# A change to a kernel

A Trainium2 kernel in raw Bass. Each change is traced through the code before it is run; then its result is given, and at the end why.

## The inputs

From the reference program:

~~~python
kernel_name = 'mk_gps_d4_gnn_r32_3acf6d'
~~~

The reference program's inputs, by name, type and shape:

~~~text
x: float32 [3125, 256]
src: int32 [50000]
dst: int32 [50000]
edge_weight: float32 [50000]
node_vec: float32 [3125]
L0_gnn_weight: float32 [256, 256]
L0_gnn_bias: float32 [256]
L0_mix_Wq: float32 [256, 256]
L0_mix_bq: float32 [256]
L0_mix_Wk: float32 [256, 256]
L0_mix_bk: float32 [256]
L0_mix_Wv: float32 [256, 256]
L0_mix_bv: float32 [256]
L0_mix_Wo: float32 [256, 256]
L0_mix_bo: float32 [256]
L0_mix_W1: float32 [256, 1024]
L0_mix_b1: float32 [1024]
L0_mix_W2: float32 [1024, 256]
L0_mix_b2: float32 [256]
L0_mix_ln1_g: float32 [256]
L0_mix_ln1_b: float32 [256]
L0_mix_ln2_g: float32 [256]
L0_mix_ln2_b: float32 [256]
L0_ffn_Wr: float32 [256, 8]
L0_ffn_br: float32 [8]
L0_ffn_W1: float32 [8, 256, 256]
L0_ffn_b1: float32 [8, 256]
L0_ffn_g1: float32 [8, 256]
L0_ffn_be1: float32 [8, 256]
L0_ffn_m1: float32 [8, 256]
L0_ffn_v1: float32 [8, 256]
L0_ffn_W2: float32 [8, 256, 256]
L0_ffn_b2: float32 [8, 256]
L0_ffn_g2: float32 [8, 256]
L0_ffn_be2: float32 [8, 256]
L0_ffn_m2: float32 [8, 256]
L0_ffn_v2: float32 [8, 256]
L0_ffn_Wo: float32 [8, 256, 256]
L0_ffn_bo: float32 [8, 256]
L1_gnn_W1: float32 [512, 256]
L1_gnn_a_src1: float32 [1, 4, 128]
L1_gnn_a_dst1: float32 [1, 4, 128]
L1_gnn_b1: float32 [512]
L1_gnn_W2: float32 [256, 512]
L1_gnn_a_src2: float32 [1, 1, 256]
L1_gnn_a_dst2: float32 [1, 1, 256]
L1_gnn_b2: float32 [256]
L1_mix_kln_weight: float32 [8, 1, 32]
L1_mix_kln_bias: float32 [8, 1, 32]
L1_mix_vln_weight: float32 [8, 1, 32]
L1_mix_vln_bias: float32 [8, 1, 32]
L1_ffn_Wr: float32 [256, 8]
L1_ffn_W1s: float32 [256, 1024]
L1_ffn_b1s: float32 [1024]
L1_ffn_W2s: float32 [1024, 256]
L1_ffn_b2s: float32 [256]
L1_ffn_W1p: float32 [8, 256, 1024]
L1_ffn_b1p: float32 [8, 1024]
L1_ffn_W2p: float32 [8, 1024, 256]
L1_ffn_b2p: float32 [8, 256]
L2_gnn_W1: float32 [256, 256]
L2_gnn_a_src1: float32 [4, 64]
L2_gnn_a_dst1: float32 [4, 64]
L2_gnn_b1: float32 [256]
L2_gnn_W2: float32 [256, 256]
L2_gnn_a_src2: float32 [1, 256]
L2_gnn_a_dst2: float32 [1, 256]
L2_gnn_b2: float32 [256]
L2_mix_t: float32 [4]
L2_mix_w_qkv: float32 [256, 384]
L2_mix_mem_kv: float32 [2, 4, 32, 4]
L2_mix_w_out: float32 [128, 256]
L2_mix_b_out: float32 [256]
L2_mix_g_out: float32 [256]
L2_mix_g_pre: float32 [256]
L2_ffn_attention_mask: float32 [8, 1, 1, 128]
L2_ffn_wr: float32 [256, 1]
L2_ffn_br: float32 [1]
L2_ffn_w1: float32 [256, 1024]
L2_ffn_b1: float32 [1024]
L2_ffn_w2: float32 [1024, 256]
L2_ffn_b2: float32 [256]
L3_gnn_gat_w: float32 [256, 256]
L3_gnn_gat_a_src: float32 [4, 64]
L3_gnn_gat_a_tgt: float32 [4, 64]
L3_gnn_gat_b: float32 [256]
L3_gnn_ln_local_g: float32 [256]
L3_gnn_ln_local_b: float32 [256]
L3_gnn_ln_global_g: float32 [256]
L3_gnn_ln_global_b: float32 [256]
L3_gnn_ln2_g: float32 [256]
L3_gnn_ln2_b: float32 [256]
L3_gnn_in_proj_w: float32 [512, 256]
L3_gnn_conv_w: float32 [256, 4]
L3_gnn_conv_b: float32 [256]
L3_gnn_x_proj_w: float32 [48, 256]
L3_gnn_dt_proj_w: float32 [256, 16]
L3_gnn_dt_proj_b: float32 [256]
L3_gnn_A_log: float32 [256, 16]
L3_gnn_D_param: float32 [256]
L3_gnn_out_proj_w: float32 [256, 256]
L3_gnn_wl: float32 [256, 256]
L3_gnn_wg: float32 [256, 256]
L3_gnn_ff1_w: float32 [512, 256]
L3_gnn_ff1_b: float32 [512]
L3_gnn_ff2_w: float32 [256, 512]
L3_gnn_ff2_b: float32 [256]
L3_mix_Wq: float32 [256, 256]
L3_mix_Wk: float32 [256, 256]
L3_mix_Wv: float32 [256, 256]
L3_mix_Wm: float32 [256, 256]
L3_mix_W1: float32 [512, 512]
L3_mix_W2: float32 [512, 256]
L3_mix_g1: float32 [256]
L3_mix_b1: float32 [256]
L3_mix_g2: float32 [256]
L3_mix_b2: float32 [256]
L3_ffn_gate_w: float32 [256, 8]
L3_ffn_gate_b: float32 [8]
L3_ffn_w1: float32 [8, 256, 1024]
L3_ffn_b1: float32 [8, 1024]
L3_ffn_w2: float32 [8, 1024, 256]
L3_ffn_b2: float32 [8, 256]
~~~

## The kernel

This version passes the check below. Parts that the changes do not touch are left out, as marked.

~~~python
from contextlib import ExitStack
import concourse.bass as bass
from concourse import mybir
from concourse.alu_op_type import AluOpType as ALU
F32 = mybir.dt.float32
BF16 = mybir.dt.bfloat16
I32 = mybir.dt.int32
ACT = mybir.ActivationFunctionType
AX = mybir.AxisListType
ts = bass.ts
N = 3125
E = 50000
D = 256
KD = D // 128
P = 125
T = N // P
U = 5
CW = 448
NCH = 7
NC = NCH * CW
FE = -(-E // 128)
F = -(-FE // 4) * 4
# ... lines 23 to 28 stand in the diff
TT = ET // CT
NEG = -1e30
BLOCKS = 8
VECTORS = ["L0_mix_ln1_g", "L0_mix_ln1_b", "L0_mix_ln2_g", "L0_mix_ln2_b", "L0_mix_bq", "L0_mix_bo", "L2_mix_g_pre",
           "L2_mix_g_out", "L2_mix_b_out", "L3_gnn_ln_global_g", "L3_gnn_ln_global_b", "L3_gnn_ln_local_g",
           "L3_gnn_ln_local_b", "L3_gnn_ln2_g", "L3_gnn_ln2_b", "L3_gnn_dt_proj_b", "L3_gnn_conv_b", "L3_gnn_D_param",
           "L3_mix_g1", "L3_mix_b1", "L3_mix_g2", "L3_mix_b2"]
SMALL = {"L0_mix_b1": 8, "L0_mix_b2": 2, "L1_ffn_b1s": 8, "L1_ffn_b2s": 2, "L2_ffn_b1": 8, "L2_ffn_b2": 2, "L3_gnn_ff1_b": 4,
         "L3_gnn_ff2_b": 2}
BN = ["b1", "g1", "be1", "m1", "v1", "b2", "g2", "be2", "m2", "v2", "bo"]
SMALL.update({"L0_ffn_" + x: 16 for x in BN})
class Stage:
    count = 0
    def __init__(self, nc):
        self.nc = nc
        self.mem = ExitStack()
        self.sems = []
        Stage.count += 1
        self.n = Stage.count
    def sb(self, name, shape, dt=F32):
        return self.mem.enter_context(self.nc.sbuf_tensor(f"{name}_{self.n}", shape, dt))
    def sem(self, name):
        s = self.nc.alloc_semaphore(f"{name}_{self.n}")
        self.sems.append(s)
        return s
    def __enter__(self):
        return self
    def __exit__(self, *exc):
        if exc[0] is None and self.sems:
            self.nc.clear_and_free_semaphores(self.sems)
            self.nc.all_engine_barrier()
        self.mem.close()
class Chain:
    def __init__(self, eng, sem, base=0):
        self.eng, self.sem, self.base, self.n = eng, sem, base, 0
    def __call__(self, ins):
        self.n += 1
        ins.then_inc(self.sem, 1)
        self.eng.wait_ge(self.sem, self.base + self.n)
def blocks(v, n=128):
    return v.rearrange("(m p) -> p m", p=n)
def over(ap, n):
    return bass.AP(ap.tensor, ap.offset, [[0, n]] + [list(d) for d in ap.ap])
def norm_cols(nc, G, src, dst, gain=None, shift=None, add=None, unbounded=False):
    C = dst if add is None else src
    with Stage(nc) as s:
        xs, sqs = [[s.sb(f"{x}{j}", [128, CW]) for j in range(2)] for x in ("xs", "sqs")]
        sq = [s.sb(f"sq{j}", [128, KD, CW]) for j in range(2)]
        root = s.sb("root", [128, NC])
        halves, mean_done, cen_done, sq_done, sq_sums, var_done, ln_done, root_done, steps = [
            s.sem(x) for x in ("halves", "mean", "cen", "sq", "sq_sums", "var", "ln", "root", "steps")]
        PS = G.PS
        with nc.Block() as block:
            @block.gpsimd
            def _(pool):
                def half_sum(i):
                    if i >= 2:
                        pool.wait_ge(mean_done, i - 1)
                    pool.tensor_tensor(xs[i % 2][:, :], src[:, 0, ts(i, CW)], src[:, 1, ts(i, CW)], ALU.add).then_inc(halves, 1)
                half_sum(0)
                half_sum(1)
                for i in range(NCH):
                    if i >= 2:
                        pool.wait_ge(var_done, i - 1)
                    pool.wait_ge(sq_done, i + 1)
                    pool.tensor_tensor(sqs[i % 2][:, :], sq[i % 2][:, 0, :], sq[i % 2][:, 1, :], ALU.add).then_inc(sq_sums, 1)
                    if i + 2 < NCH:
                        half_sum(i + 2)
            @block.tensor
            def _(pe):
                def mean(i):
                    pe.wait_ge(halves, i + 1)
                    if i >= 4:
                        pe.wait_ge(cen_done, i - 3)
                    pe.matmul(PS[:, i % 4, 0:CW], G.mean[:, :], xs[i % 2][:, :], start=True, stop=True).then_inc(mean_done, 1)
                mean(0)
                mean(1)
                for i in range(NCH):
                    pe.wait_ge(sq_sums, i + 1)
                    if i >= 4:
# ... lines 109 to 300 left out
def rows_to_cols(nc, G, rows, M, dst, add=False):
    mo = M // 128
    with Stage(nc) as s:
        turned, out_done = [s.sem(x) for x in ("turned", "out")]
        with nc.Block() as block:
            @block.tensor
            def _(pe):
                pe.sem_inc(turned, U)
                for i in range(T // U):
                    for u in range(U):
                        pe.wait_ge(out_done, i * U + u + 1)
                        for m in range(mo):
                            mm = pe.transpose(G.PS[:, u, m * P:(m + 1) * P], rows[:, i * U + u, ts(m, 128)], G.ident[0:P, 0:P])
# ... lines 314 to 329 left out
def elu_to_cols(nc, G, rows, M, dst):
    mo = M // 128
    with Stage(nc) as s:
# ... lines 333 to 335 left out
        with nc.Block() as block:
            @block.tensor
            def _(pe):
                for t in range(T):
# ... lines 340 to 342 left out
                    for m in range(mo):
                        mm = pe.transpose(PS[:, t % 6, m * P:(m + 1) * P], rows[:, t, ts(m, 128)], G.ident[0:P, 0:P])
# ... lines 345 to 530 left out
def finish(nc, G, src, out):
    with Stage(nc) as s:
        rows = s.sb("rows", [P, T, D])
        by_row = src[:, :, 0:N].rearrange("p m (q t) -> p m q t", t=T)
        stored, turned, out_done = [s.sem(x) for x in ("stored", "turned", "out")]
        def store(eng, j):
            for i in range(j, T // U, 2):
                eng.wait_ge(out_done, (i + 1) * U)
                eng.dma_start(out.rearrange("(p t) d -> p t d", t=T)[:, i * U:(i + 1) * U, :],
                              rows[:, i * U:(i + 1) * U, :]).then_inc(stored, 16)
        with nc.Block() as block:
# ... lines 542 to 558 left out
            def _(v):
                for t in range(T):
                    v.wait_ge(turned, t + 1)
                    v.tensor_copy(rows[:, t, :], G.PS[0:P, t % 6, 0:D]).then_inc(out_done, 1)
def cols_to_rows(nc, G, src, rows, kb=KD):
    with Stage(nc) as s:
        turned, out_done = [s.sem(x) for x in ("turned", "out")]
        with nc.Block() as block:
# ... lines 567 to 576 left out
            def _(v):
                v.sem_inc(out_done, U)
                for i in range(T // U):
                    for u in range(U):
                        t = i * U + u
                        v.wait_ge(turned, U + t + 1)
                        v.tensor_copy(rows[:, ts(t, 1), :].rearrange("p a m -> p (a m)"),
# ... lines 584 to 692 left out
class Spread(Idle):
    def __init__(self, G, s, put, top, far):
        self.G, self.put, self.top, self.far = G, put, top, far
        self.rows = s.sb("token_rows", [P, T, D])
# ... lines 697 to 705 left out
    def vector_first(self, v):
        for t in range(T):
            v.wait_ge(self.turned, t + 1)
            v.tensor_copy(self.rows[:, t, :], self.G.PS[0:P, 6 + t % 2, 0:D]).then_inc(self.copied, 1)
    def gpsimd(self, pool):
        for t in range(T):
            pool.wait_ge(self.copied, t + 1)
            for a in range(self.top):
                pool.indirect_dma_start(self.far[:, :], bass.IndirectOffsetOnAxis(ap=self.put[:, t, a:a + 1], axis=0),
                                        self.rows[:, t, :], None).then_inc(self.moved, 16)
# ... lines 716 to 752 left out
def experts_ffn(nc, G, w1, b1, w2, b2, F, func, n, S, NT, tile_expert):
    MH, RB = F // 128, S // 128
    with Stage(nc) as s:
# ... lines 756 to 764 left out
        rows = lambda of, t: of[ts(t, S), :].rearrange("(a p) d -> p a d", p=128)
        expert = lambda eng, t: t if tile_expert is None else eng.value_load(tile_expert[0:1, ts(t, 1)], min_val=0, max_val=n - 1)
        with nc.Block() as block:
            @block.sync
            def _(sp):
                sp.sem_inc(freed, 2)
                for i in range(NT // 2):
                    for j in range(2):
# ... lines 773 to 775 left out
                        sp.dma_start(X[j][:, :, :], rows(G.slots, t)).then_inc(loaded[j], 16)
# ... lines 777 to 846 left out
            def _(pool):
                for i in range(NT // 2):
                    for j in range(2):
                        t = i * 2 + j
                        pool.wait_ge(y_done, 2 + (t + 1) * RB)
                        pool.dma_start(rows(G.results, t), Y[j][:, :, :]).then_inc(stored[j], 16)
# ... lines 853 to 867 left out
def routed_ffn(nc, G, I, wr, br, experts, n, top, func, S, shared=None):
# ... lines 869 to 893 left out
def bn_ffn(nc, G, I, out, n_exp=8):
# ... lines 895 to 981 left out
                    c(v.tensor_tensor(SH[:, l, :], SH[:, l, :], a("be"), ALU.add))
# ... lines 983 to 1120 left out
def outer_sums(nc, G, Kr, Vr, dst, ksum=None, kb=KD, extra=None, scale=1.0):
    with Stage(nc) as s:
        Z = s.sb("Z", [P, 128])
        S = s.sb("S", [128, kb])
# ... lines 1125 to 1209 left out
def key_value_sums(nc, G, wk, wv, bk, bv, kv, ksum):
    V0, RS = D, 4
    with Stage(nc) as s:
# ... lines 1213 to 1216 left out
        S = s.sb("S", [128, KD])
# ... lines 1218 to 1410 left out
                    pe.matmul(G.PS[:, 1, 0:HID], G.ones[:, :], tr[:, :], start=True, stop=True).then_inc(turned, 1)
                @block.scalar
                def _(act):
                    act.wait_ge(ready, 3)
                    act.activation(R[:, :, 0:HID], R[:, :, 0:HID], ACT.Exp).then_inc(exp_done, 1)
                    act.activation(K, K, ACT.Exp).then_inc(exp_done, 1)
                    act.activation(mem[:, 0, :], mem[:, 0, :], ACT.Exp).then_inc(exp_done, 1)
            outer_sums(nc, G, R[:, :, HID:2 * HID], R[:, :, 2 * HID:3 * HID], ctxm, sums, kb=1,
                       extra=(mem[:, 0, :], mem[:, 1, :]))
            def divide(c, v):
                c(v.tensor_reduce(part[:, :], sums[:, 0, :], AX.X, ALU.max))
                c(v.reciprocal(part[:, :], part[:, :]))
                c(v.tensor_scalar(ctxm[:, 0, :], ctxm[:, 0, :], part[:, 0:1], None, ALU.mult))
                c(v.memset(q[:, :, N:NC], 0.0))
            vec_steps(nc, divide)
            rows_to_cols(nc, G, R[:, :, 0:HID], HID, q)
        attend_cols(nc, G, q, ctxm, None, q, kb=1)
        y = xr
        dense_cols(nc, G, q, 1, p("w_out"), KD, y, bias=G.vec("L2_mix_b_out"))
        rms_cols(nc, G, y, G.xT, G.vec("L2_mix_g_out"), add=G.xT)
        add_cols(nc, flat3(G.xT), flat3(G.xn))
def mix3(nc, G, I):
    p = lambda n: I["L3_mix_" + n]
    with Stage(nc) as s:
        q = s.sb("q", [128, KD, NC])
        linear_attention(nc, G, p("Wq"), p("Wk"), p("Wv"), None, None, None, q)
        cat = s.sb("cat", [128, 4, NC])
        msg = cat[:, 2:4, :]
        dense_cols(nc, G, q, KD, p("Wm"), KD, msg)
        norm_cols(nc, G, msg, msg, gain=G.vec("L3_mix_g1"), shift=G.vec("L3_mix_b1"))
        copy_cols(nc, cat[:, 0:2, :], G.xn[:, :, :])
        ffn(nc, G, cat, 4, p("W1"), G.zero, p("W2"), G.zero, 512, ACT.Relu, q, base=False)
        norm_cols(nc, G, q, G.xT, gain=G.vec("L3_mix_g2"), shift=G.vec("L3_mix_b2"), add=G.xT)
        add_cols(nc, flat3(G.xT), flat3(G.xn))
class ScoreWeights:
    def __init__(self, G, I, s):
        p = lambda n: I[n]
        flat3a, flat2a = lambda n: p(n).rearrange("a h c -> (a h c)"), lambda n: p(n).rearrange("h c -> (h c)")
        self.G = G
        self.layers = [(p("L1_gnn_W1"), 2, 512, 4, flat3a("L1_gnn_a_src1"), flat3a("L1_gnn_a_dst1")),
                       (p("L1_gnn_W2"), 4, D, 1, flat3a("L1_gnn_a_src2"), flat3a("L1_gnn_a_dst2")),
                       (p("L2_gnn_W1_T"), 2, D, 4, flat2a("L2_gnn_a_src1"), flat2a("L2_gnn_a_dst1")),
                       (p("L2_gnn_W2_T"), 2, D, 1, flat2a("L2_gnn_a_src2"), flat2a("L2_gnn_a_dst2")),
                       (p("L3_gnn_gat_w"), 2, D, 4, flat2a("L3_gnn_gat_a_src"), flat2a("L3_gnn_gat_a_tgt"))]
        self.A = [s.sb(f"A{i}", [128, W // 128, 2 * H]) for i, (_, _, W, H, _, _) in enumerate(self.layers)]
        self.Wt = [s.sb(f"Wt{i}", [128, W // 128, kc * 128]) for i, (_, kc, W, _, _, _) in enumerate(self.layers)]
        self.O = [s.sb(f"O{i}", [128, kc, 2 * H]) for i, (_, kc, _, H, _, _) in enumerate(self.layers)]
        self.zeroed, self.mm_done, self.copied, self.stored = [s.sem("score_" + x) for x in ("zeroed", "mm", "copied", "stored")]
        self.loaded = [s.sem(f"score_loaded{i}") for i in range(len(self.layers))]
    def gpsimd(self, pool):
        for a in self.A:
            pool.memset(a[:, :, :], 0.0).then_inc(self.zeroed, 1)
    def load(self, act):
        for i, (wt, _, W, H, a_src, a_dst) in enumerate(self.layers):
            act.dma_start(self.Wt[i][:, :, :], wt.rearrange("(c p) k -> p c k", p=128)).then_inc(self.loaded[i], 16)
            act.wait_ge(self.zeroed, i + 1)
            m = min(W // H, 128)
            for j, a in enumerate((a_src, a_dst)):
                for r in range(0, W, m):
                    h, p0 = r // (W // H), r % 128
                    act.dma_start(self.A[i][p0:p0 + m, r // 128, j * H + h:j * H + h + 1],
                                  a[r:r + m].rearrange("(p a) -> p a", a=1)).then_inc(self.loaded[i], 16)
    def tensor(self, pe):
        for i, (_, kc, W, H, _, _) in enumerate(self.layers):
            pe.wait_ge(self.loaded[i], 16 * (1 + 2 * (W // min(W // H, 128))))
            for k in range(kc):
                for c in range(W // 128):
                    mm = pe.matmul(self.G.PS[:, 3, i * 32 + k * 2 * H:i * 32 + (k + 1) * 2 * H], self.Wt[i][:, c, ts(k, 128)], self.A[i][:, c, :],
                                   start=(c == 0), stop=(c == W // 128 - 1))
            mm.then_inc(self.mm_done, 1)
    def vector(self, v):
        for i, (_, kc, _, H, _, _) in enumerate(self.layers):
            v.wait_ge(self.mm_done, len(self.layers))
            v.tensor_copy(self.O[i][:, :, :], self.G.PS[:, 3, i * 32:i * 32 + kc * 2 * H].rearrange("p (k h) -> p k h", k=kc)).then_inc(self.copied, 1)
    def sync(self, sp):
        for i, (_, kc, _, H, _, _) in enumerate(self.layers):
            sp.wait_ge(self.copied, i + 1)
            sp.dma_start(self.G.wa[i].rearrange("(k p) h -> p k h", p=128), self.O[i][:, :, :]).then_inc(self.stored, 16)
        sp.wait_ge(self.stored, 16 * len(self.layers))
class Scatter(Idle):
    def __init__(self, G, s, later):
        self.G, self.now = G, FE - later
# ... lines 1493 to 1498 stand in the diff
        for f in range(self.now, FE):
            self.send(pool, f)
    def sync(self, sp):
        sp.wait_ge(self.scattered, 16 * FE)
        sp.dma_start(self.G.edges[:, :, :], self.G.sorted[0:ET * 128, :].rearrange("(p j) w -> p j w", p=128)).then_inc(self.fetched, 16)
        sp.wait_ge(self.fetched, 16)
def sort_edges(nc, G, I, scatter):
    MAGIC = 12582912.0
    NBATCH, NQ, GB = F // FB, F // 4, FB // 4
    with Stage(nc) as s:
        raw, val = s.sb("raw", [128, 2, 4, 128], I32), s.sb("val", [128, 2, 4, 128])
        col, hi, lo = [s.sb(x, [128, 2, F]) for x in ("col", "hi", "lo")]
        rows, fill = scatter.rows, s.sb("fill", [128, ET, 4], I32)
        oh = [s.sb(f"oh{j}", [128, FB, P], BF16) for j in range(2)]
        oh_hi, src_hi = s.sb("oh_hi", [128, F, T], BF16), [s.sb(f"src_hi{j}", [128, FB, T], BF16) for j in range(2)]
        dst_lo, src_lo = [s.sb(x, [128, 2, 4, P], BF16) for x in ("dst_lo", "src_lo")]
        ohT = [s.sb(f"ohT{j}", [P, 4, 128]) for j in range(2)]
        cnt = s.sb("cnt", [P, 3, 5, T])
        tot, ends, base_b = [s.sb(x, [128, T]) for x in ("tot", "ends", "base_b")]
        tot_i = s.sb("tot_i", [128, T], I32)
        batch_i, batch_no, bucket_f = s.sb("batch_i", [1, NG], I32), s.sb("batch_no", [1, NG]), s.sb("bucket_f", [1, NG])
        ranks, base, place = [s.sb(x, [128, F]) for x in ("ranks", "base", "place")]
        place_i, tile_i = scatter.place, s.sb("tile_i", [128, FB], I32)
        low_f, tile_f = s.sb("low_f", [128, FB]), s.sb("tile_f", [128, FB])
        near, lo_b = [s.sb(f"near{j}", [128, 512]) for j in range(4)], s.sb("lo_b", [128, 2, F], BF16)
        near_got, row_stored = [s.sem(f"near{j}") for j in range(4)], s.sem("row_stored")
        junk, junk2 = s.sb("junk", [128, 4, 128]), s.sb("junk2", [128, 4, T])
        late = s.sb("late", [128, 2])
        spare_i, spare, bad, none = s.sb("spare_i", [P, T], I32), s.sb("spare", [P, T]), s.sb("bad", [P, T]), s.sb("none", [P, T])
        start0 = s.sb("start0", [P, T])
        low_i = s.sb("low_i", [P, T], I32)
        made, loaded, filled, turned, steps, hot, tallied, deg, summed = [s.sem(x) for x in (
            "made", "loaded", "filled", "turned", "steps", "hot", "tallied", "deg", "summed")]
        hotT_mm, hotT_out, cnt_made, ranked, looked, based, dst_hot, src_hot, counted, src_done, placed = [s.sem(x) for x in (
            "hotT_mm", "hotT_out", "cnt_made", "ranked", "looked", "based", "dst_hot", "src_hot", "counted", "src_done",
            "placed")]
        src_hi_made, place_steps = s.sem("src_hi_made"), s.sem("place_steps")
        chosen = s.sem("chosen")
        vectors, cleared, nothing_made = [s.sem(x) for x in ("vectors", "cleared", "nothing")]
        nothing = s.sb("nothing", [128, 4 * D])
        scores = ScoreWeights(G, I, s)
        PS = G.PS
        with nc.Block() as block:
            @block.sync
            def _(sp):
                sp.wait_ge(made, 1)
                for j, name in enumerate(("src", "dst")):
                    whole = 128 * 128 * 3
                    sp.dma_start(raw[:, j, 0:3, :], I[name][0:whole].rearrange("(g r p) -> r g p", r=128, p=128)).then_inc(loaded, 16)
                    sp.dma_start(raw[0:6, j, 3, :], I[name][whole:whole + 768].rearrange("(r p) -> r p", p=128)).then_inc(loaded, 16)
                    sp.dma_start(raw[6:7, j, 3, 0:E - whole - 768],
                                 I[name][whole + 768:E].rearrange("(r p) -> r p", r=1)).then_inc(loaded, 16)
                sp.wait_ge(steps, 1)
                whole = 128 * 128 * 3
                sp.dma_start(G.dst_row[0:whole].rearrange("(g r p) -> r g p", r=128, p=128), val[:, 1, 0:3, :]).then_inc(row_stored, 16)
                sp.dma_start(G.dst_row[whole:F * 128].rearrange("(r p) -> r p", p=128), val[0:F - 384, 1, 3, :]).then_inc(row_stored, 16)
                sp.dma_start(G.noise[:, :], I["node_vec"].rearrange("(t p) -> p t", p=P)).then_inc(vectors, 16)
                for i, name in enumerate(VECTORS):
                    sp.dma_start(G.vectors[:, i, :], blocks(I[name])).then_inc(vectors, 16)
                for name in SMALL:
                    flat = I[name] if len(I[name].shape) == 1 else I[name].rearrange("e f -> (e f)")
                    sp.dma_start(G.small(name), blocks(flat)).then_inc(vectors, 16)
                sp.wait_ge(made, 3)
                sp.dma_start(G.sorted[0:ET * 128, :].rearrange("(p j) w -> p j w", p=128), fill[:, :, :]).then_inc(filled, 16)
                sp.wait_ge(row_stored, 32)
                sp.wait_ge(nothing_made, 1)
                for r in range(0, 24 * 384, 512):
                    sp.dma_start(G.slots[r:r + 512, :].rearrange("(p a) d -> p (a d)", p=128), nothing[:, :]).then_inc(cleared, 16)
                sp.dma_start(G.gate[0:8, N:NC], G.zero[0:8, 0:NC - N]).then_inc(cleared, 16)
                n_fills = 0
                for h in (1, 4):
                    w = (ET + T) * h
                    for a in range(0, w, CW):
                        b = min(a + CW, w)
                        sp.dma_start(G.fills[h].rearrange("(p j) h -> p (j h)", p=128)[:, a:b], G.zero[:, 0:b - a]).then_inc(cleared, 16)
                        n_fills += 1
                for q in range(NQ):
                    if q >= 4:
                        sp.wait_ge(ranked, q - 3)
                    sp.dma_start(near[q % 4][:, :], over(G.dst_row[512 * q:512 * q + 512], 128)).then_inc(near_got[q % 4], 16)
                sp.wait_ge(vectors, 16 * (len(VECTORS) + len(SMALL) + 1))
                scores.sync(sp)
                sp.wait_ge(cleared, 16 * (19 + n_fills))
            @block.gpsimd
            def _(pool):
                pool.memset(raw[:, :, :, :], N).then_inc(made, 1)
                scores.gpsimd(pool)
# ... lines 1586 to 1657 left out
            def _(v):
# ... lines 1659 to 1671 left out
                for k in range(NBATCH):
# ... lines 1673 to 1676 left out
                    if k == 0:
                        c(v.memset(rows[:, :, :], 0))
                        c(v.tensor_copy(rows[:, :, 0], col[:, 0, :]))
                        c(v.tensor_copy(rows[:, :, 1:2].bitcast(F32).rearrange("p f a -> p (f a)"), col[:, 1, :]))
                        c(v.tensor_copy(rows[:, :, 2:3].bitcast(F32).rearrange("p f a -> p (f a)"), lo[:, 1, :]))
# ... lines 1682 to 1875 left out
def edge_weights(nc, G, AL, H, TW, loops, everywhere, sums, spare=None):
# ... lines 1877 to 1879 left out
    with Stage(nc) as s:
# ... lines 1881 to 1896 left out
        split, hot, gathered, taken, summed, steps, dmoved, dgot, dload, zturned, tail, ready, rows_done, exp_done, back, out = [
            s.sem(x) for x in ("split", "hot", "gathered", "taken", "summed", "steps", "dmoved", "dgot", "dload", "zturned", "tail",
                               "ready", "rows", "exp", "back", "out")]
# ... lines 1900 to 1905 left out
        with nc.Block() as block:
# ... lines 1907 to 1922 left out
            def _(sp):
                def rows(k):
# ... lines 1925 to 1934 left out
                rows(0)
                rows(1)
                for k in range(NQ // 2):
                    if k + 2 < NQ // 2:
                        rows(k + 2)
# ... lines 1940 to 2042 left out
                    c(v.tensor_tensor(z, PS[0:TT, 4 + g, 0:H * 128].rearrange("p (h q) -> p h q", h=H), L[:, g, :, :], ALU.add))
                    c(v.scalar_tensor_tensor(out=z, in0=z, scalar=0.2, in1=z, op0=ALU.mult, op1=ALU.max))
                    if everywhere:
                        c(v.tensor_tensor(z, z, G.pad[:, g, :].unsqueeze(1).to_broadcast([TT, H, 128]), ALU.add))
                        return
                    for h in range(H):
                        ins = v.tensor_tensor_scan(L[:, g, h, :], G.edge_of[:, g, 0:128], Z[:, g, h, :], NEG, ALU.add, ALU.max)
                    c(ins)
                    for h in range(H):
                        ins = v.tensor_tensor_scan(B[:, g, h, ::-1], G.edge_of[:, g, 1:129][:, ::-1], L[:, g, h, ::-1], NEG, ALU.add, ALU.max)
                    c(ins)
                for n in range(NQ + 1):
                    if n < NQ and (H == 1 or n % 2 == 0):
                        if n >= 3:
                            v.wait_ge(gathered, n - 2)
                        v.wait_ge(got[(n // 2) % RR], 16 * (n // 2 // RR + 1))
                        v.tensor_scalar(hotT[n % 3][:, :], rowb[(n // 2) % RR][:, 512 * (n % 2):512 * (n % 2) + 512], G.pidx[0:P, :], None,
                                        ALU.is_equal).then_inc(hot, 1)
                    if n >= 2:
                        total(n - 2)
                    if n >= 1:
                        take(n - 1)
                    for g in chunk_at.get(n, []) if n < NQ else []:
                        chunk(g)
                total(NQ - 1)
                for g in chunk_at.get(NQ, []):
                    chunk(g)
                if everywhere:
                    c(v.tensor_reduce(one[:, :], flat(Z), AX.X, ALU.max))
                    v.sem_inc(ready, 1)
                    v.wait_ge(rows_done, 1)
                    c(v.tensor_reduce(top[:, :], PS[0:1, 0, 0:TT], AX.X, ALU.max))
                    v.sem_inc(ready, 1)
                    v.wait_ge(rows_done, 2)
                    c(v.tensor_copy(wide[:, :], PS[0:TT, 1, 0:1]))
                    v.tensor_scalar(flat(Z), flat(Z), wide[:, :], None, ALU.subtract).then_inc(tail, 1)
                    return
                v.sem_inc(ready, 1)
                c(v.memset(rowI[:, :, :], NEG))
                v.wait_ge(rows_done, 1)
                c(v.tensor_tensor_scan(rowF[:, 0, :], G.gates[0:H, 0, :], PS[0:H, 0, 0:ET], NEG, ALU.add, ALU.max))
                c(v.tensor_tensor_scan(rowF[:, 1, ::-1], G.gates[0:H, 1, ::-1], PS[0:H, 1, 0:ET][:, ::-1], NEG, ALU.add, ALU.max))
                c(v.tensor_tensor(rowI[:, 0, 1:ET], rowF[:, 0, 0:ET - 1], G.cont[0:H, 1:ET], ALU.add))
                c(v.tensor_tensor(rowI[:, 1, 0:ET - 1], rowF[:, 1, 1:ET], G.cont[0:H, 1:ET], ALU.add))
                v.sem_inc(ready, 1)
                v.wait_ge(rows_done, 2)
                c(v.tensor_copy(sc[:, :, :, :], PS[0:TT, 2, 0:2 * CT * H].rearrange("p (a c h) -> p a c h", a=2, c=CT)))
                for j, mask in enumerate((G.in_first, G.in_last)):
                    for g in range(CT):
                        for h in range(H):
                            ins = v.scalar_tensor_tensor(out=B[:, g, h, :], in0=mask[:, g, :], scalar=sc[:, j, g, h:h + 1],
                                                         in1=B[:, g, h, :], op0=ALU.add, op1=ALU.max)
                    c(ins)
                if loops:
                    c(v.tensor_tensor(flat(Z), flat(Z), flat(B), ALU.subtract))
                    for g in range(CT):
                        ins = v.tensor_tensor(B[:, g, :, :], B[:, g, :, :], G.ends_run[:, g, :].unsqueeze(1).to_broadcast([TT, H, 128]),
                                              ALU.mult)
                    ins.then_inc(tail, 1)
                else:
                    v.tensor_tensor(flat(Z), flat(Z), flat(B), ALU.subtract).then_inc(tail, 1)
class EdgeSums:
    def __init__(self, G, s, table, W, H, TW, acc, slots, room=None, bank=0, banks=None, split=None, clock=True):
        self.G, self.table, self.W, self.H, self.TW, self.acc, self.slots = G, table, W, H, TW, acc, slots
        self.HT = TW.shape[2] if H else 0
        self.WH = W + self.HT
        self.wide = self.WH > 512
        self.bank, self.clock = bank, clock and not self.wide
        self.banks = banks or (3 if self.wide else 5)
        self.C = W // H if H else W
        self.split = split or (0 if H <= 1 else H // 2)
        if room is None:
            self.R = s.sb("R", [128, slots, self.WH])
        else:
            self.R = room[:, 0:slots * self.WH].rearrange("p (u w) -> p u w", u=slots)
        self.hot = [s.sb(f"hot{j}", [128, TB, P]) for j in range(HB)]
        self.got = [s.sem(f"got{j}") for j in range(slots)]
        self.summed, self.put, self.hot_done, self.tails, self.low, self.high = [s.sem("edge_" + x) for x in (
            "summed", "put", "hot", "tails", "low", "high")]
    def gather(self, pool, g):
# ... lines 2123 to 2128 stand in the diff
        eng.wait_ge(self.got[g % self.slots], 16 * (g // self.slots + 1))
    def scalar(self, act, g):
        if not self.H:
            return
        u, C = g % self.slots, self.C
        self.landed(act, g)
        for h in range(self.split, self.H):
            ins = act.activation(self.R[:, u, h * C:(h + 1) * C], self.R[:, u, h * C:(h + 1) * C], ACT.Copy, scale=self.TW[:, g, h:h + 1])
        ins.then_inc(self.high, 1)
    def one_hots(self, v, b):
        if b >= HB:
            v.wait_ge(self.summed, (b - HB + 1) * TB)
        v.tensor_tensor(self.hot[b % HB][:, :, :], self.G.iota[:, :].unsqueeze(1).to_broadcast([128, TB, P]),
                        self.G.edges[:, b * TB:(b + 1) * TB, 2:3].bitcast(F32).to_broadcast([128, TB, P]),
                        ALU.is_equal).then_inc(self.hot_done, 1)
    def scale(self, v, b):
        if not self.H:
            return
        g, n = b * TB, self.split
        u = g % self.slots
        if g >= self.slots:
            v.wait_ge(self.summed, g + TB - self.slots)
        v.tensor_copy(self.R[:, u:u + TB, self.W:self.WH], self.TW[:, g:g + TB, :]).then_inc(self.tails, 1)
        if n:
            for j in range(TB):
                self.landed(v, g + j)
            r = self.R[:, u:u + TB, 0:n * self.C].rearrange("p t (h c) -> p t h c", h=n)
            v.tensor_tensor(r, r, self.TW[:, g:g + TB, 0:n].unsqueeze(3).to_broadcast([128, TB, n, self.C]), ALU.mult).then_inc(self.low, 1)
    def targets(self, nc, b):
        _, blocks_of = nc.values_load_multi_w_load_instructions(
            self.G.bucket[0:1, ts(b, TB)], engines=[mybir.EngineType.DVE], min_val=0, max_val=T - 1,
            skip_runtime_bounds_check_because="a count of at most T - 1 comparisons that hold")
        return blocks_of
    def add(self, v, g, b):
        k = g % self.banks
        v.wait_ge(self.summed, g + 1)
        if g:
            v.wait_ge(self.put, g)
        to = self.acc[:, ts(b, 1), 0:self.WH].rearrange("p a w -> p (a w)")
        if self.wide:
            to = to.rearrange("p (a w) -> p a w", a=2)
            v.tensor_tensor(to, to, self.G.PS[0:P, 2 * k:2 * k + 2, 0:self.WH // 2], ALU.add).then_inc(self.put, 1)
        else:
            v.tensor_tensor(to, to, self.G.PS[0:P, self.bank + k, 0:self.WH], ALU.add).then_inc(self.put, 1)
    def tensor(self, pe, g):
        u, k, half, b = g % self.slots, g % self.banks, self.WH // 2, g // TB
        hot = self.hot[b % HB][:, g % TB, :]
        pe.wait_ge(self.hot_done, b + 1)
        if self.H:
            pe.wait_ge(self.tails, b + 1)
            pe.wait_ge(self.high, g + 1)
        if self.split:
            pe.wait_ge(self.low, b + 1)
        if not self.H:
            self.landed(pe, g)
        if g >= self.banks:
            pe.wait_ge(self.put, g - self.banks + 1)
        if self.wide:
            for a in range(2):
                mm = pe.matmul(self.G.PS[0:P, 2 * k + a, 0:half], hot, self.R[:, u, a * half:(a + 1) * half], start=True, stop=True)
        else:
            mm = pe.matmul(self.G.PS[0:P, self.bank + k, 0:self.WH], hot, self.R[:, u, :], start=True, stop=True)
        mm.then_inc(self.summed, 1)
        if self.clock:
            keep_clock(pe, self.G)
def keep_clock(pe, G):
    pe.matmul(G.PS[:, 6, 0:4 * P], G.ident_b[:, :], G.iota_b[:, :].unsqueeze(1).to_broadcast([128, 4, P]), start=True, stop=True)
def aggregate(nc, G, sums, early=0, own=None, ranking=None):
    NB = ET // TB
    with Stage(nc) as s:
        own_here = s.sem("own")
        with nc.Block() as block:
            @block.sync
            def _(sp):
                if ranking:
                    ranking.sync(sp)
                if own is not None:
                    sp.dma_start(own[:, :, :], sums.table.rearrange("(t p) d -> p t d", p=P)).then_inc(own_here, 16)
                    sp.wait_ge(own_here, 16)
            @block.gpsimd
# ... lines 2209 to 2415 left out
        to = dst[:, :, 0:N].rearrange("p m (q t) -> p m q t", t=T)
# ... lines 2417 to 2466 left out
def gather_to_cols(nc, G, far, index, dst):
    with Stage(nc) as s:
        rows = s.sb("rows", [P, T, D])
        got = [s.sem(f"got{i}") for i in range(T // U)]
        turned, out_done = s.sem("turned"), s.sem("out")
        with nc.Block() as block:
            @block.gpsimd
            def _(pool):
                for t in range(T):
                    pool.indirect_dma_start(rows[:, t, :], None, far[:, :],
                                            bass.IndirectOffsetOnAxis(ap=index[:, t:t + 1], axis=0)).then_inc(got[t // U], 16)
            @block.tensor
            def _(pe):
                for t in range(T):
# ... lines 2481 to 2484 left out
                    for m in range(KD):
                        mm = pe.transpose(G.PS[:, t % 6, m * P:(m + 1) * P], rows[:, t, ts(m, 128)], G.ident[0:P, 0:P])
# ... lines 2487 to 2766 left out
def gnn3(nc, G, I):
    p = lambda n: I["L3_gnn_" + n]
    S, R = 16, 16
# ... lines 2770 to 2852 left out
        G.blockmask, G.before, G.upto = sb("blockmask", [128, 128]), sb("before", [P, P]), sb("upto", [P, P])
        G.after = sb("after", [128, 128])
# ... lines 2855 to 2934 left out
~~~

## The check

Each version is built for the chip and then run in the instruction-level simulator with its race detector on. The run must end, and the outputs must be finite and agree with the reference within bounds. A version can fail by a data race, a semaphore race, a deadlock, NaN or inf, wrong values, a read of memory that it has not written, or a refusal by the build. The simulator fills memory that was never written with NaN and refuses most reads of bytes that still belong to an earlier tile.

## Change 1, to the kernel above

~~~diff
--- before.py
+++ after.py
@@ -23,6 +23,7 @@
 FB = 28
 EB = 1
 HB, TB = 3, 4
+IN_FLIGHT = 4
 NG = -(-((E + T * (EB * 128 - 1)) // (EB * 128)) // 8) * 8
 ET = NG * EB
 CT = 4
@@ -1493,6 +1494,8 @@
         self.rows, self.place = s.sb("edge_rows", [128, F, 4], I32), s.sb("edge_place", [128, F], I32)
         self.scattered, self.fetched = s.sem("scattered"), s.sem("fetched")
     def send(self, pool, f):
+        if f > IN_FLIGHT:
+            pool.wait_ge(self.scattered, 16 * (f - IN_FLIGHT))
         pool.indirect_dma_start(self.G.sorted[:, :], bass.IndirectOffsetOnAxis(ap=self.place[:, f:f + 1], axis=0),
                                 self.rows[:, f, :], None).then_inc(self.scattered, 16)
     def gpsimd(self, pool):
@@ -2123,6 +2126,8 @@
         u = g % self.slots
         if g >= self.slots:
             pool.wait_ge(self.summed, g - self.slots + 1)
+        if g >= IN_FLIGHT:
+            self.landed(pool, g - IN_FLIGHT)
         pool.indirect_dma_start(self.R[:, u, 0:self.W], None, self.table[:, :],
                                 bass.IndirectOffsetOnAxis(ap=self.G.edges[:, g, 0:1], axis=0)).then_inc(self.got[u], 16)
     def landed(self, eng, g):
~~~

### Trace

1. The diff, hunk by hunk.
- Hunk 1 adds the Python constant `IN_FLIGHT = 4`. It touches no memory.
- Hunk 2, `Scatter.send`: before the indirect DMA of edge column f, gpsimd waits on `scattered` at `16 * (f - IN_FLIGHT)` when f > 4. The buffers `rows`, `place` and `G.sorted` and their indices are unchanged.
- Hunk 3, `EdgeSums.gather`: for g >= 4, gpsimd also waits through `self.landed(pool, g - IN_FLIGHT)` on `got[(g-4) % slots]`. The written slot `R[:, u]` is unchanged.

2. Hunk 1: is the name defined before use, and does it move another constant? It stands beside `TB` at module level and is read only inside methods. `TB` is also 4, but no printed line derives from `IN_FLIGHT` except the two new waits. This closes at the definition.

3. Hunk 3, values. `landed` is `eng.wait_ge(self.got[g % self.slots], 16 * (g // self.slots + 1))`. Take 8 slots as an example, since the callers' value is left out.
- g=4 waits `got[0]` >= 16. The only DMA issued on `got[0]` is gather 0, which adds exactly 16.
- g=8 first waits `summed` >= 1, then `got[4]` >= 16 from gather 4.
- g=12 waits `got[0]` >= 32, from gathers 0 and 8.
- The last, g=ET-1, waits on gather ET-5 in the same way.

4. Can two gathers be in flight on one `got`? Gather g on slot u first waits `summed` >= g - slots + 1, and the matmul of g - slots ran only after that slot had landed. The matmul is held by `self.landed(pe, g)`, or by `high`, which follows `self.landed(act, g)`. So at most one DMA is outstanding per semaphore, and the full count means the data has landed. Where slots is below 4, the awaited gather was consumed before the `summed` wait passed, so the threshold already stands. This closes at `pool.wait_ge(self.summed, g - self.slots + 1)`.

5. Can hunk 3 hang? The awaited gather is four places earlier in the same pool program. Its DMA needs no engine after issue, and `got` only climbs within the stage. The extra wait is satisfied by work already issued, so there is no cycle. An early call in another block keeps the same property as long as gathers run in rising g, which the printed `aggregate` does not show in full.

6. Hunk 2, values. FE = ceil(50000/128) = 391.
- f=0..4: no wait, so five DMAs are issued, all with `.then_inc(self.scattered, 16)`.
- f=5: waits `scattered` >= 16, with DMAs 0..4 outstanding and up to 80 increments possible.
- f=6: waits >= 32, with 0..5 issued, up to 96.
- f=200: waits >= 3136, with 200 DMAs issued, up to 3200.
- f=390: waits >= 6176, with 390 issued, up to 6240.
The threshold is always at or below the issued total, so no wait hangs. The comparison `>` rather than `>=` lets five be outstanding, which is harmless for progress.

7. Which increments meet the wait at f=5? Is it DMA 0's 16? Nothing orders DMAs 0..4: all are issued by gpsimd with no wait between them in `send`. The Trainium skill (DMA: Bandwidth & Descriptors) states that DMAs on one queue are not ordered in completion, and that with two DMAs in flight on one semaphore a wait for the earlier one's count can pass on the later one's engine completions. So value 16 can come from DMA 3, or from a mix of all five. A wait inside the range of outstanding increments is met by different increments on different schedules. Unseen waits in `sort_edges` around the calls to `send` (for example on `placed`) likely order inputs before issue, and waits of that kind do not order these completions. The one other printed wait on it is `sp.wait_ge(self.scattered, 16 * FE)`, which takes the full total, 6256, and is therefore unambiguous.

8. Does the ambiguous wait harm data? `rows` and `place` are held whole, one column per f, and no buffer is reused on the strength of the new wait. `G.sorted` is read by sync only after 6256. Values therefore stay right and no memory race follows. The fault lies in the semaphore wait itself. The contrast is visible in `near_got[q % 4]` and `got`, where partial progress is tracked with one semaphore per slot.

9. Operands and space: no operand or allocation is added. The extra pool waits only delay later pool work. Sync's wait for all scatters still follows complete issue in `for f in range(self.now, FE)`, so no cycle is visible.

10. Weighing: hunk 3 closes on its per-slot semaphores. Hunk 2 puts intermediate thresholds on one semaphore shared by five unordered DMAs, first met at f=5 in the edge sort. The forecast is a semaphore race there, with finite and correct values otherwise. What remains open is whether the detector credits one gpsimd queue with ordered completion.

Verdict before the run: it fails with a semaphore race (chance of passing: 21 in 100).

### Result

The version failed with a semaphore race.

~~~text
SemaphoreRace: Pool (I-619) waits for semaphore $100 scattered_3 >= 16, which can be met by Pool (I-604) (incremented it to 16) and also by Pool (I-616) (incremented it to 80): on hardware the wait may pass after either.
~~~

## Trying a fix

Step 7 found this: the first new wait in `send`, `scattered_3 >= 16` by Pool I-619, can be met by I-604 at 16 or I-616 at 80. The repair must wait only for everything issued; draining each batch of `IN_FLIGHT` does so and keeps the cap and the one semaphore.

~~~diff
--- before.py
+++ after.py
@@ -1495,6 +1495,6 @@
         self.scattered, self.fetched = s.sem("scattered"), s.sem("fetched")
     def send(self, pool, f):
-        if f > IN_FLIGHT:
-            pool.wait_ge(self.scattered, 16 * (f - IN_FLIGHT))
+        if f and f % IN_FLIGHT == 0:
+            pool.wait_ge(self.scattered, 16 * f)
         pool.indirect_dma_start(self.G.sorted[:, :], bass.IndirectOffsetOnAxis(ap=self.place[:, f:f + 1], axis=0),
                                 self.rows[:, f, :], None).then_inc(self.scattered, 16)
~~~

At f=4 the wait needs 64, the sum of scatters 0 to 3, and at f=388 it needs 6208. Later increments come from DMAs issued after the wait, so none can stand in, and at most four are outstanding. The final 6256 for sync stays. The risk is a left-out caller that sends columns out of rising order, which would hang, or a fault in hunk 3 that this race hid. Both look unlikely. Chance of passing: 91 in 100.

The patched version passed the check.

The run confirms that a wait for all issued scatters removes the race; the patched version was not run on a chip. It cures the fault but adds more order than needed: f=4 waits for scatters 0 to 3, so the overlap across batches is lost. "must wait only for everything issued" is too strong: one semaphore per in-flight lane in `send`, with matching waits in `sync`, would also serve. Rising order was a guess at left-out callers, and another order would not always hang: column 5 sent before column 4 could bring 80 to the wait for 64, which is a race again.

## Why change 1 failed

A wait that different unordered increments can meet is a race. The message states that rule, and the Trainium skill's DMA page gives its basis: DMAs with no wait between them are unordered in completion.

In the printed lines, the kernel before the change had only the full wait, `16 * FE`, which takes every increment.

On a chip the early pass would only loosen the throttle. No printed line reuses `rows` or `place` because of it, and `G.sorted` is read after 6256. By the code, only the checker objects (not run).

The trace in hindsight. Step 7 decided it, and step 6 had already given the 80 that the message prints. Recounted: 391 columns, 3136 of 3200 at f=200, 6176 of 6240 at f=390, and 6256 in total all hold. One clause of step 6 is false: it credits the five outstanding DMAs to `>` rather than `>=`, but `>=` would only add a wait for 0 at f=4, and it is the threshold `16 * (f - IN_FLIGHT)` that allows five. The result settles step 10's doubt for this wait: the detector does not credit these scatters on the gpsimd queue with ordered completion here. The patched version leaves `gather` as change 1 made it, so the per-slot wait of steps 3 to 5 passes there, though no run tested that hunk alone. Step 5 assumed rising g in left-out lines. Step 7 set aside unseen waits around `send`, and the message shows that none ordered the two scatters it names.

To carry over. When a throttle is added to a stream of DMAs, check whether its wait is below the total that outstanding DMAs can bring to that semaphore. A wait for the full total issued so far, with every later DMA issued after the wait, is unambiguous but drains the stream. A partial count is safe where every increment that it leaves out is ordered after the wait or after the increments that it counts. One semaphore per in-flight lane is a way to get that, with a final wait that covers each lane's own count.
